# A change to a kernel

A Trainium2 kernel in raw Bass. Each change is traced through the code before it is run; then its result is given, and at the end why.

## The inputs

From the reference program:

~~~python
kernel_name = 'mk_hybrid_d1_jaxref_r4_5c62de'
~~~

The reference program's inputs, by name, type and shape:

~~~text
L0_attn_a_x: float32 [4, 512, 512]
L0_attn_a_gamma: float32 [512]
L0_attn_a_beta: float32 [512]
L0_attn_a_W1: float32 [128, 512]
L0_attn_a_b1: float32 [128]
L0_attn_a_W2: float32 [64, 128]
L0_attn_a_b2: float32 [64]
L0_attn_a_W3: float32 [1, 64]
L0_attn_a_b3: float32 [1]
L0_attn_a_Wqkv: float32 [192, 512]
L0_attn_a_bqkv: float32 [192]
L0_attn_a_Wout: float32 [512, 64]
L0_attn_a_bout: float32 [512]
L0_attn_b_W_attn: float32 [512, 1536]
L0_attn_b_W_proj: float32 [512, 512]
L0_attn_b_lambda_q1: float32 [512]
L0_attn_b_lambda_k1: float32 [512]
L0_attn_b_lambda_q2: float32 [512]
L0_attn_b_lambda_k2: float32 [512]
L0_ffn_w_gate_up: float32 [4096, 512]
L0_ffn_w_down: float32 [512, 2048]
~~~

## The kernel

This version passes the check below. Parts that the changes do not touch are left out, as marked.

~~~python
from collections import Counter
from contextlib import ExitStack
import concourse.bass as bass
from concourse import mybir
ALU = mybir.AluOpType
ACT = mybir.ActivationFunctionType
AX = mybir.AxisListType
F32 = mybir.dt.float32
F32R = mybir.dt.float32r
BF16 = mybir.dt.bfloat16
F16 = mybir.dt.float16
P = 128
B, S, D = 4, 512, 512
NT = S // P
ND = D // P
F1, F2 = 128, 64
TOPK = max(1, int(S * 0.1))
HA, KA = 32, 64
HB, HDB = 16, 16
INTER = 2048
NI = INTER // P
LN_EPS = 1e-5
LAMBDA_INIT = 0.8 - 0.6 * 1.0
MASKED = -1e30
TAKEN = -3e38
SENTINEL = 3e38
KEPT_ABOVE = -2.9e38
PAD = (-TOPK) % 8
HALVES = 6
STACK = 16 * (HALVES + 1)
class Queue:
    def __init__(self, engine):
        self.engine, self.seen = engine, {}
    def wait_ge(self, sem, value):
        if value > self.seen.get(sem.name, 0):
            self.engine.wait_ge(sem, value)
            self.seen[sem.name] = value
class Chain:
    def __init__(self, queue, sem):
        self.queue, self.sem, self.count = queue, sem, 0
    def __call__(self, instruction):
        self.count += 1
        instruction.then_inc(self.sem, 1)
        self.queue.wait_ge(self.sem, self.count)
def numbered(order):
    seen, nth = Counter(), {}
    for step in order:
        seen[step[0]] += 1
        nth[step] = seen[step[0]]
    return nth
class Core:
    pass
def build(nc, d):
    with ExitStack() as ctx:
# ... lines 55 to 57 left out
        k.pool, k.sp = Queue(nc.gpsimd), Queue(nc.sync)
        queues = (k.pe, k.dve, k.act, k.pool, k.sp)
        def signal(name):
            return ctx.enter_context(nc.semaphore(name))
        def sb(mem, name, shape, dt=F32):
            return mem.enter_context(nc.sbuf_tensor(name, shape, dt))
        k.flag, k.sb = signal, sb
        k.ps = ctx.enter_context(nc.psum_tensor("ps", [P, 8, 512], F32))
        k.x = sb(ctx, "x", [P, B * NT, D])
        k.ident = sb(ctx, "ident", [P, P])
# ... lines 68 to 82 left out
        for step in pair_order:
# ... lines 84 to 86 left out
        for queue in queues:
# ... lines 88 to 96 left out
        order = order_of_attention_a()
        k.nth = numbered(order)
        heads_stage = attention_a(k, p, a, heads_mem, k.nth)
        for n, step in enumerate(order):
# ... lines 101 to 108 left out
        for step in order[n:] + later_units():
# ... lines 110 to 113 left out
        for queue in queues:
# ... lines 115 to 117 left out
        for queue in queues:
# ... lines 119 to 123 left out
        for step in first_unit() + later_units():
            for program in ffn_stage:
                program(*step)
        k.sp.wait_ge(stored, 16 * B)
def load_root(k):
    k.act.wait_ge(k.pool_setup, IDENT_READY)
    k.nc.scalar.activation(k.root_unused[:, :], k.ident[:, 0:1], ACT.Sqrt)
def x_statistics(k, tile):
    k.dve_chain(k.nc.vector.bn_stats(k.x_stats[:, tile, :], k.x[:, tile, :]))
    k.dve_chain(k.nc.vector.bn_aggr(k.x_mv[:, tile, :], k.x_stats[:, tile, :]))
def vector_rsqrt(k, var, sd, r0, t, rs):
    k.dve_chain(k.nc.vector.reciprocal(r0, sd))
    k.dve_chain(k.nc.vector.tensor_tensor(t, r0, r0, ALU.mult))
    k.dve_chain(k.nc.vector.scalar_tensor_tensor(t, t, -0.5, var, ALU.mult, ALU.mult))
    k.dve_chain(k.nc.vector.scalar_tensor_tensor(rs, t, 1.5, r0, ALU.add, ALU.mult))
def x_rsqrt(k, var_made, sd_made, n=1, at=slice(0, B * NT)):
    k.nc.vector.tensor_scalar(k.x_var[:, at], k.x_mv[:, at, 1], LN_EPS, None, ALU.add).then_inc(var_made, 1)
    k.dve.wait_ge(var_made, n)
    k.act.wait_ge(var_made, n)
    k.nc.scalar.activation(k.x_sd[:, at], k.x_var[:, at], ACT.Sqrt).then_inc(sd_made, 1)
    k.dve.wait_ge(sd_made, n)
    vector_rsqrt(k, k.x_var[:, at], k.x_sd[:, at], k.x_r0[:, at], k.x_t[:, at], k.x_rs[:, at])
EARLY_ROWS, LATE_ROWS = slice(0, 2 * NT), slice(2 * NT, B * NT)
CHUNK = 16
CHUNKS = B * HA // CHUNK
LEAD, KEYS_AHEAD = 36, 1
FIRST = ("stats_low", "stats_high", "first_var", "first_root", "y_low", "y_high", "y_stats_low", "y_stats_high",
         "second_var", "second_root", "z_low", "z_high", "turn0", "turn1", "turn2", "turn3", "features", "row_sum",
         "largest", "turn_largest", "spread_largest", "scale", "parts", "upper_halves", "row_bias", "lower_halves")
FIRST_LATER = {0: ("x_low",), 1: ("x_high", "qk"), 3: ("values",), 5: ("qk_low",), 7: ("values_out",)}
NEXT = {8: ("stats_low",), 9: ("stats_high",), 10: ("first_var",), 13: ("first_root",), 14: ("y_low",), 15: ("y_high",),
        16: ("y_stats_low",), 17: ("y_stats_high",), 18: ("second_var", "x_low"), 20: ("x_high",),
        21: ("second_root",), 22: ("z_low",), 23: ("z_high",), 24: ("turn0",), 25: ("turn1",), 26: ("turn2",),
        27: ("turn3",), 29: ("features",), 30: ("row_sum",), 33: ("largest",), 34: ("turn_largest",),
        38: ("spread_largest",), 42: ("scale",), 43: ("parts",), 44: ("upper_halves",), 46: ("row_bias",),
        48: ("lower_halves",), 49: ("qk",), 52: ("qk_low",), 53: ("values",), 57: ("values_out",)}
N_PAIR, NG = 20, 6
def order_of_pairs():
    order = [step for part in FIRST for step in (("project", 0, part), ("split_w2",))[:1 + (part == "turn1")]]
# ... lines 163 to 168 left out
            order.append(("pair", tile, r))
# ... lines 170 to 182 left out
                order += [("project", 0, part) for part in FIRST_LATER.get(at, ())]
            if b + 1 < B:
                order += [("project", b + 1, part) for part in NEXT.get(at, ())]
    order += [("layer2", *step) for step in behind] + [("sim", B * NT - 1)]
    return order + rounds
def order_of_attention_a():
    order = [("own_keys", n) for n in range(KEYS_AHEAD)]
    side, weighted, places, last_tile = [], [], [], [("top", B * NT - 1, i) for i in range(8)]
    maxima = iter([(c, h, pair) for c in range(CHUNKS) for h in range(CHUNK) for pair in range(2)])
    def next_maxima():
        for c, h, pair in [at for at in (next(maxima, None),) if at]:
            order.append(("scores", c, h, pair))
            if pair == 0 and CHUNK * c + h + KEYS_AHEAD < CHUNKS * CHUNK:
                order.append(("own_keys", CHUNK * c + h + KEYS_AHEAD))
            if (h, pair) == (CHUNK - 1, 1):
                places.append(("place", c))
    def place():
        while places and ("scores", places[0][1], CHUNK - 1, 1) not in order[-3:]:
            order.append(places.pop(0))
    for i in range(LEAD):
        next_maxima()
        place()
        if i % 2 == 0 and 0 <= i // 2 - 2 < NT:
            order.append(("turn", 0, i // 2 - 2))
        if i == 2 * CHUNK - 4:
            order.append(("values", 0))
    for c in range(CHUNKS - 1):
        b = c // 2
        if c % 2 == 0 and b + 1 < B:
            side += [("turn", b + 1, t) for t in range(NT)]
        for i in range(2 * CHUNK):
            keys, h = divmod(i, CHUNK)
            if h % 2 == 0:
                next_maxima()
            order += [("exp", c, keys, h, 0), ("exp", c, keys, h, 1)]
            place()
            if h % 2:
                next_maxima()
            if weighted and h % 2 == 0:
                order.append(weighted.pop(0))
                if order[-1][1:] == (c - 1, 1, CHUNK // 4 - 1, 1) and c % 2 == 0:
                    side[:0] = finish_steps(b - 1)
            if h % 4 == 3:
                weighted += [("weighted", c, keys, h // 4, j) for j in range(2)]
            if side and i % 2:
                order.append(side.pop(0))
            if c == 0 and i % 4 == 2:
                order.append(last_tile.pop(0))
            if (c % 2, i) == (0, 16) and b + 1 < B:
                order.append(("values", b + 1))
            if (c, i) == (CHUNKS - 2, 4):
                order.append(("early_root",))
    beside = iter(FIRST_ROWS)
    for h in range(CHUNK):
        for keys in range(2):
            order.append(("last_exp", h, keys))
            if weighted:
                order.append(weighted.pop(0))
        order += next(beside, [])
# ... lines 242 to 248 left out
OF_HEADS = ("own_keys", "values", "turn", "scores", "place", "exp", "last_exp", "weighted", "divide", "feature",
            "project_a", "early_root")
def finish_steps(b):
    steps = []
    for t in range(NT + 2):
        if t < NT:
            steps.append(("divide", b, t))
        if 1 <= t <= NT:
            steps.append(("feature", b, t - 1))
        if t >= 2:
            steps.append(("project_a", b, t - 2))
    return steps
# ... lines 261 to 266 left out
    a.qs = sb(mem, "qs", [STACK, B, 2, S], F32R)
# ... lines 268 to 276 left out
    a.own_keys_made, a.v_aug_made, a.mask_turned, a.scores_done, a.exp_in, a.ex_made, a.weighted_done = (
        signal(n) for n in ("own_keys_made", "v_aug_made", "mask_turned", "scores_done", "exp_in", "ex_made",
                            "weighted_done"))
    a.var_made, a.sd_made = signal("ffn1_var_made"), signal("ffn1_sd_made")
    return a
class AllFree:
    def rows(self, queue):
        return
    exp_banks = keys = last_banks = exponentials = all = rows
class Freed:
    def __init__(self, a):
        self.a = a
    def rows(self, queue):
        queue.wait_ge(self.a.own_keys_made, CHUNKS * CHUNK)
        queue.wait_ge(self.a.v_aug_made, 4 * B)
        queue.wait_ge(self.a.mask_turned, NT * B)
        queue.wait_ge(self.a.scores_done, 2 * CHUNK * CHUNKS)
        queue.wait_ge(self.a.exp_in, 4 * CHUNK * (CHUNKS - 1))
    def exp_banks(self, queue):
        queue.wait_ge(self.a.ex_made, 4 * CHUNK * (CHUNKS - 1))
    def keys(self, queue):
        queue.wait_ge(self.a.exp_in, 4 * CHUNK * (CHUNKS - 1) + 2 * CHUNK)
    def last_banks(self, queue):
        queue.wait_ge(self.a.ex_made, 4 * CHUNK * (CHUNKS - 1) + 2 * CHUNK)
    def exponentials(self, queue):
        self.keys(queue)
        queue.wait_ge(self.a.weighted_done, CHUNK * CHUNKS)
    def all(self, queue):
        self.exponentials(queue)
        queue.wait_ge(self.a.x_added, B * NT)
# ... lines 307 to 370 left out
TURNS = ("turn0", "turn1", "turn2", "turn3")
TOP, LEAST = 2.0 ** 14, 1e-12
SIDE_BANKS = (4, 5)
def pairs(k, p, a):
    nc, d, ps, x = k.nc, k.d, k.ps, k.x
    pe, dve, act, pool, sp, chain = k.pe, k.dve, k.act, k.pool, k.sp, k.dve_chain
    x_dram = d["x"].rearrange("b (t p) n -> b p t n", p=P)
    def side(use):
        return SIDE_BANKS[use % 2]
    SIDE_USES = 8
    def side_free(queue, use):
        b, i = divmod(use - 2, SIDE_USES)
        if b < 0:
            return
        if i < 4:
            queue.wait_ge(p.xn_made, ND * b + i + 1)
        elif i == 4:
            queue.wait_ge(p.parts_made, b + 1)
        elif i == 5:
            queue.wait_ge(p.row_bias_made, b + 1)
        elif i == 6:
            queue.wait_ge(p.qk_split, b + 1)
        else:
            queue.wait_ge(p.v_made, b + 1)
    def turn_largest(n, bank):
        pe.wait_ge(p.largest_made, 2 * n + 1)
        nc.tensor.transpose(ps[0:1, bank, 0:P], p.largest[:, 0:1], k.ident[:, :]).then_inc(p.largest_turned, 1)
    def spread_largest(n, bank):
        pe.wait_ge(p.largest_made, 2 * n + 2)
        nc.tensor.matmul(ps[:, bank, P:P + 1], p.ones_row[:, :], p.largest_one[:, :], start=True,
                         stop=True).then_inc(p.largest_spread, 1)
    def largest_of_all(n, bank):
        dve.wait_ge(p.largest_turned, n + 1)
        nc.vector.tensor_reduce(p.largest_one[:, :], ps[0:1, bank, 0:P], AX.X, ALU.max).then_inc(p.largest_made, 1)
    def scale_of_largest(n, bank, scale):
        dve.wait_ge(p.largest_spread, n + 1)
        chain(nc.vector.tensor_scalar(scale[:, 0:1], ps[:, bank, P:P + 1], LEAST, 1.0 / TOP, ALU.max, ALU.mult))
        chain(nc.vector.reciprocal(scale[:, 0:1], scale[:, 0:1]))
        chain(nc.vector.tensor_scalar(scale[:, 1:2], scale[:, 0:1], -1.0, None, ALU.mult))
    def halves(words):
        return words.bitcast(F16).rearrange("p (s two) -> p s two", two=2)
    for t in range(NT):
        queue = nc.scalar if t % 2 else nc.sync
# ... lines 414 to 421 left out
    nc.sync.dma_start(p.b3_all[:, :], d["b3"].partition_broadcast(P)).then_inc(p.small, 16)
    sp.wait_ge(k.pool_setup, W3_ZERO)
    for half in range(2):
        nc.sync.dma_start(p.w3_slide[F2 * half:F2 * half + F2, 30 + half:31 + half], d["w3_t"]).then_inc(p.small, 16)
# ... lines 426 to 431 left out
    nc.sync.dma_start(a.wout_t[KA:KA + 1, :], d["bout"]).then_inc(a.small, 16)
    nc.gpsimd.memset(k.ident[:, :], 0.0).then_inc(k.pool_setup, 1)
    pool.wait_ge(k.pool_setup, 1)
    nc.gpsimd.affine_select(out=k.ident[:, :], in_=k.ident[:, :], compare_op=ALU.not_equal, fill=1.0, base=0,
                            pattern=[[-1, P]], channel_multiplier=1).then_inc(k.pool_setup, 1)
    pool.wait_ge(k.pool_setup, 2)
    nc.gpsimd.tensor_copy(k.ident_bf[:, :], k.ident[:, :]).then_inc(k.pool_setup, 1)
    nc.gpsimd.memset(p.w3_slide[:, :], 0.0).then_inc(k.pool_setup, 1)
    pool.wait_ge(k.pool_setup, 4)
    nc.gpsimd.memset(p.ones_row[:, :], 1.0).then_inc(k.pool_setup, 1)
    pool.wait_ge(k.pool_setup, 5)
    nc.gpsimd.memset(a.qs[96:STACK, :, :, :].bitcast(F32), 0.0).then_inc(k.pool_setup, 1)
    pool.wait_ge(k.pool_setup, 6)
    nc.gpsimd.memset(a.ks[96:STACK, :, :, :], 1.0).then_inc(k.pool_setup, 1)
    def sim_of(tile):
        return a.last_sim[:, :] if tile == B * NT - 1 else p.sim[:, tile % 2, :]
    def best_of(tile):
        return a.last_best[:, :] if tile == B * NT - 1 else p.best[:, :]
# ... lines 450 to 540 left out
    def vector(kind, *at):
# ... lines 542 to 553 left out
        elif kind == "project":
# ... lines 555 to 588 left out
            elif part == "largest":
# ... lines 590 to 594 left out
                nc.vector.tensor_tensor(p.largest[:, 0:1], p.largest[:, 0:1], p.largest[:, 1:2],
                                        ALU.max).then_inc(p.largest_made, 1)
            elif part == "spread_largest":
                largest_of_all(b + 1, side(uses + 5))
# ... lines 599 to 743 left out
    def gpsimd(kind, *at):
        if kind == "sim":
            tile, = at
            sim = sim_of(tile)
            pool.wait_ge(k.pool_setup, STACKS_EDGED)
            pool.wait_ge(a.mask_made, tile - 1)
            nc.gpsimd.memset(sim[:, S:S + PAD], SENTINEL)
            pool.wait_ge(p.sim_copied, tile + 1)
            nc.gpsimd.affine_select(out=sim[:, 0:S], in_=sim[:, 0:S], compare_op=ALU.not_equal, fill=0.0,
                                    base=(tile % NT) * P, pattern=[[-1, S]],
                                    channel_multiplier=1).then_inc(p.sim_made, 1)
    def sync(kind, *at):
        if kind == "project" and at[1] == "qk_low":
            b = at[0]
            sp.wait_ge(p.qk_split, b + 1)
            for u in range(2):
                for t, (q_src, k_src) in enumerate(((p.qk_hi, p.qk_hi), (p.qk_lo, p.qk_hi), (p.qk_hi, p.qk_lo))):
                    for dst, src, first in ((a.qs, q_src, 0), (a.ks, k_src, KA)):
                        at_u = first + 32 * u
                        nc.sync.dma_start(dst[32 * t:32 * t + 32, b, u, :].bitcast(F32),
                                          src[at_u:at_u + 32, :].bitcast(F32)).then_inc(p.stacked[b % 2], 16)
    return tensor, vector, scalar, gpsimd, sync
def attention_a(k, p, a, mem, nth):
    nc, ps, x = k.nc, k.ps, k.x
    pe, dve, act, pool, sp, chain = k.pe, k.dve, k.act, k.pool, k.sp, k.dve_chain
    sb, signal = k.sb, k.flag
    N_EX, N_KEYS = 16, 28
    EXP_BANKS, OUT_BANK, SIDE_BANK = (4, 5), 6, 7
    GROUPS = CHUNK // 4
    first_keys = sb(mem, "first_keys", [STACK, CHUNK, S], F32R)
    maxes = sb(mem, "maxes", [P, 2, NT, CHUNK])
    max_t = sb(mem, "max_t", [CHUNK, S], F32R)
# ... lines 776 to 786 left out
    scores_done, exp_in, ex_made, weighted_done = a.scores_done, a.exp_in, a.ex_made, a.weighted_done
    edges_made, mask_t_made, maxes_made, maxes_turned, max_t_made, ao_t_made = (
        signal(n) for n in ("edges_made", "mask_t_made", "maxes_made", "maxes_turned", "max_t_made", "ao_t_made"))
# ... lines 790 to 792 left out
    in_place = [signal("maxima_even"), signal("maxima_odd")]
    side_bank, side_before, users, last = {}, {}, 0, {}
    for step in nth:
        if step[0] not in ("turn", "place", "divide", "feature", "project_a"):
            continue
        bank = SIDE_BANK
        if step[0] in ("divide", "feature", "project_a") and step[1] == B - 1:
# ... lines 800 to 802 left out
    def side_free(step):
        before = side_before[step]
        if before is None:
            if side_bank[step] != SIDE_BANK:
                pe.wait_ge(ex_made, LAST_EXP)
                pe.wait_ge(k.ffn_flags["turned_by_dve"], 4)
        elif before[0] == "turn":
            pe.wait_ge(mask_t_made, nth[before])
        elif before[0] == "place":
            pe.wait_ge(max_t_made, nth[before])
        elif before[0] == "divide":
            pe.wait_ge(ao_made, nth[before])
        elif before[0] == "feature":
            pe.wait_ge(feat_made, nth[before])
        else:
            pe.wait_ge(a.x_added, nth[before])
    EDGES = GROUPS + 2
    pe.wait_ge(a.small, a.small_all)
    act.wait_ge(a.small, a.small_all)
    LAST_EXP, ROOMS = 4 * CHUNK * (CHUNKS - 1), N_EX + N_KEYS - CHUNK
    def nth_exp(c, keys, h, j):
        return 2 * (CHUNK * (2 * c + keys) + h) + j
    def own_keys(n):
        i = n % N_KEYS
        return first_keys[:, i, :] if i < CHUNK else more_keys[:, i - CHUNK, :]
    def nth_pair(h, keys):
        return LAST_EXP + 2 * h + keys
    def room(h, keys):
        i = (4 * h + 2 * keys + N_EX) % ROOMS
        return key_rooms[0][:, i - N_EX:i - N_EX + 2, :] if i >= N_EX else ex[:, i:i + 2, :]
    def values_of(c, keys, h, j):
        if c == CHUNKS - 1:
            return room(h, keys)[:, j, :]
        return ex[:, nth_exp(c, keys, h, j) % N_EX, :]
    def room_free(h, keys):
        i = 4 * h + 2 * keys
        if i >= ROOMS:
            group, t = divmod(i - ROOMS, 16)
            act.wait_ge(weighted_done, LAST_EXP // 4 + 4 * group + t % 4 + 2)
        elif i >= N_KEYS - CHUNK:
            act.wait_ge(weighted_done, LAST_EXP // 4)
    def tensor(kind, *at):
        step = (kind, *at)
# ... lines 846 to 852 left out
                                        k.ident_bf[:, :])
            s.then_inc(mask_turned, 1)
        elif kind == "scores":
            c, h, pair = at
            b, u, n = c // 2, c % 2, CHUNK * c + h
            pe.wait_ge(own_keys_made, n + 1)
            pe.wait_ge(maxes_made, 2 * n + pair - 1)
            if h == 0:
                pe.wait_ge(a.mask_made, NT * b + NT)
                for t in range(2 * pair, 2 * pair + 2):
                    nc.tensor.matmul(ps[:, t, :], k.ident_bf[:, :], a.mask[:, NT * b + t, :], start=True, stop=True)
            for t in range(2 * pair, 2 * pair + 2):
                s = nc.tensor.matmul(ps[:, t, :], a.qs[:, b, u, t * P:t * P + P], own_keys(n),
                                     start=False, stop=True, skip_group_check=True)
            s.then_inc(scores_done, 1)
        elif kind == "place":
            c, = at
            pe.wait_ge(maxes_made, 2 * CHUNK * (c + 1))
            side_free(step)
            for t in range(NT):
                s = nc.tensor.transpose(ps[0:CHUNK, SIDE_BANK, t * P:t * P + P], maxes[:, c % 2, t, :], k.ident[:, :])
            s.then_inc(maxes_turned, 1)
        elif kind == "exp":
            c, keys, h, j = at
            b, u, n, t, i = c // 2, c % 2, CHUNK * c + h, 2 * keys + j, nth_exp(*at)
            pe.wait_ge(in_place[c % 2], 16 * (c // 2 + 1))
            pe.wait_ge(ex_made, i - 1)
            if h == 0:
                pe.wait_ge(mask_t_made, NT * b + NT)
                nc.tensor.matmul(ps[:, EXP_BANKS[j], :], k.ident_bf[:, :], mask_t[:, b % 2, t, :], start=True,
                                 stop=True)
            nc.tensor.matmul(ps[:, EXP_BANKS[j], :], own_keys(n)[:, t * P:t * P + P], a.qs[:, b, u, :],
                             start=False, stop=True, skip_group_check=True).then_inc(exp_in, 1)
        elif kind == "last_exp":
            h, keys = at
            c, n = CHUNKS - 1, CHUNK * (CHUNKS - 1) + h
            pe.wait_ge(in_place[c % 2], 16 * (c // 2 + 1))
            pe.wait_ge(maxes_made, 2 * CHUNK * CHUNKS)
            if not key_rooms:
                key_mem.close()
                key_rooms.append(sb(mem, "key_rooms", [P, N_KEYS - CHUNK, S]))
            if h == 0:
                pe.wait_ge(mask_t_made, NT * B)
                for t in range(2 * keys, 2 * keys + 2):
                    nc.tensor.matmul(ps[:, t, :], k.ident_bf[:, :], mask_t[:, (B - 1) % 2, t, :], start=True, stop=True)
            else:
                pe.wait_ge(ex_made, nth_pair(h - 1, keys) + 1)
            for t in range(2 * keys, 2 * keys + 2):
                s = nc.tensor.matmul(ps[:, t, :], own_keys(n)[:, t * P:t * P + P], a.qs[:, B - 1, 1, :],
# ... lines 902 to 928 left out
        elif kind == "feature":
            b, t = at
            pe.wait_ge(ao_made, nth["divide", b, t])
            side_free(step)
            nc.tensor.transpose(ps[0:KA, side_bank[step], 0:P], ao[:, t % 2, :, :].rearrange("p h e -> p (h e)"),
                                k.ident[:, :]).then_inc(ao_turned, 1)
        elif kind == "project_a":
            b, t = at
            pe.wait_ge(feat_made, nth["feature", b, t])
            pe.wait_ge(edges_made, EDGES)
            side_free(step)
            nc.tensor.matmul(ps[:, side_bank[step], :], ao_feat[:, t % 2, :], a.wout_t[:, :], start=True,
                             stop=True).then_inc(out_done, 1)
    def vector(kind, *at):
        step = (kind, *at)
        if kind == "early_root":
            dve.wait_ge(a.x_added, 2 * NT)
            x_rsqrt(k, a.var_made, a.sd_made, 1, EARLY_ROWS)
        elif kind == "scores":
            c, h, pair = at
            dve.wait_ge(scores_done, 2 * (CHUNK * c + h) + pair + 1)
            dve.wait_ge(maxes_turned, c - 1)
            nc.vector.tensor_reduce(maxes[:, c % 2, 2 * pair:2 * pair + 2, h], ps[:, 2 * pair:2 * pair + 2, :], AX.X,
                                    ALU.max).then_inc(maxes_made, 1)
            if at == (0, 8, 0):
                nc.vector.memset(ps[:, OUT_BANK, :], 0.0).then_inc(bank_zero, 1)
        elif kind == "divide":
            b, t = at
            sums = ps[:, side_bank[step], 0:2 * P].rearrange("p (u c r) -> p u c r", u=2, r=32)
            parts = sums[:, :, :, 0:3 * GROUPS].rearrange("p u c (g e) -> p u c g e", e=3)
            den = r_den[:, :].rearrange("p (u g c) -> p u c g", u=2, c=4)
            out = ao[:, t % 2, :, :].rearrange("p (u g c) e -> p u c g e", u=2, c=4)
            dve.wait_ge(sums_turned, nth[step])
            dve.wait_ge(ao_made, nth[step] - 1)
            dve.wait_ge(ao_turned, nth[step] - 2)
            chain(nc.vector.reciprocal(den, parts[:, :, :, :, 2]))
            for e in range(2):
                s = nc.vector.tensor_tensor(out[:, :, :, :, e], parts[:, :, :, :, e], den, ALU.mult)
            s.then_inc(ao_made, 1)
        elif kind == "project_a":
            b, t = at
            dve.wait_ge(out_done, nth[step])
            nc.vector.tensor_tensor(x[:, NT * b + t, :], x[:, NT * b + t, :], ps[:, side_bank[step], :],
                                    ALU.add).then_inc(a.x_added, 1)
            dve.wait_ge(a.x_added, nth[step])
            x_statistics(k, NT * b + t)
    def scalar(kind, *at):
        step = (kind, *at)
        if kind == "turn":
            b, t = at
            act.wait_ge(mask_turned, nth[step])
            act.wait_ge(exp_in, nth_exp(2 * (b - 1), 0, 0, 0))
            nc.scalar.activation(mask_t[:, b % 2, t, :], ps[:, SIDE_BANK, 0:S // 2].bitcast(BF16),
                                 ACT.Copy).then_inc(mask_t_made, 1)
        elif kind == "place":
            c, = at
            act.wait_ge(maxes_turned, c + 1)
            if c > 0:
                act.wait_ge(in_place[(c - 1) % 2], 16 * ((c - 1) // 2 + 1))
            nc.scalar.activation(max_t[:, :], ps[0:CHUNK, SIDE_BANK, :], ACT.Copy,
                                 scale=-1.0).then_inc(max_t_made, 1)
        elif kind == "exp":
            c, keys, h, j = at
            i = nth_exp(*at)
            if i >= N_EX:
                act.wait_ge(weighted_done, 2 * ((i - N_EX) // 8) + j + 1)
            act.wait_ge(exp_in, i + 1)
            nc.scalar.activation(ex[:, i % N_EX, :], ps[:, EXP_BANKS[j], :], ACT.Exp,
                                 scale=2.0 ** -0.5).then_inc(ex_made, 1)
        elif kind == "last_exp":
            h, keys = at
            room_free(h, keys)
# ... lines 1001 to 1003 left out
        elif kind == "weighted" and at[1:] == (1, GROUPS - 1, 1):
            c = at[0]
            act.wait_ge(weighted_done, 4 * GROUPS * (c + 1))
            if c >= 3:
                act.wait_ge(sums_turned, nth["divide", (c - 3) // 2, NT - 1])
            nc.scalar.activation(ao_t[:, c % 3, :], ps[:, OUT_BANK, :], ACT.Copy).then_inc(ao_t_made, 1)
        elif kind == "feature":
            b, t = at
            act.wait_ge(ao_turned, nth[step])
            nc.scalar.activation(ao_feat[0:KA, t % 2, :], ps[0:KA, side_bank[step], 0:P],
                                 ACT.Copy).then_inc(feat_made, 1)
    def gpsimd(kind, *at):
        if kind == "values":
# ... lines 1017 to 1037 left out
            if n >= N_KEYS:
                before, h_before = divmod(n - N_KEYS, CHUNK)
                pool.wait_ge(exp_in, nth_exp(before, 1, h_before, 1) + 1)
            nc.gpsimd.tensor_scalar(own_keys(n), a.ks[:, c // 2, c % 2, :], a.own_step[:, h:h + 1], None,
                                    ALU.mult).then_inc(own_keys_made, 1)
            own_keys_so_far[0] = n + 1
    own_keys_so_far = [0]
    def v_aug_so_far(n):
        before = list(nth)[:list(nth).index(("own_keys", n))]
        return 4 * sum(step[0] == "values" for step in before)
    def sync(kind, *at):
        if kind == "place":
            c, = at
            sp.wait_ge(max_t_made, c + 1)
            sp.wait_ge(scores_done, 2 * CHUNK * (c + 1))
            nc.sync.dma_start(a.qs[96:STACK, c // 2, c % 2, :].bitcast(F32),
                              max_t[:, :].bitcast(F32)).then_inc(in_place[c % 2], 16)
    return tensor, vector, scalar, gpsimd, sync
def of_group(values, g):
    if len(values.shape) == 5:
        values = values.rearrange("p w t h e -> p (w t) h e")
    return values.rearrange("p t (u g c) e -> p (t u) g c e", u=2, c=4)[:, :, g]
OC = 2
CHUNKS = NI // OC
PAIRS = B // 2
UNITS_F = PAIRS * NI
A_PLACE = {1: 0, 2: 1, 4: 2, 5: 3, 6: 4, 7: 5, 3: 6}
PRODUCTS = (1, 6, 5, 2, 7, 3, 4)
LAST_PRODUCTS = (1, 5, 6, 3, 7, 2, 4)
OPERANDS = (1, 2, 3, 8, 6, 5, 7, 4)
LOW_BY_POOL = (3, 7)
def plain(s):
    return s % NI == 0
def plain_to(s):
    return s // NI + 1
def products_of(s):
    return (11, 21, 12, 22) if plain(s) else PRODUCTS if s < UNITS_F - 1 else LAST_PRODUCTS
class Since:
    def __init__(self, queue, before):
        self.queue, self.before = queue, before
    def wait_ge(self, sem, value):
        if value > 0:
            self.queue.wait_ge(sem, value + self.before.get(sem.name, 0))
def split(s):
    return [("split", s, part) for part in ((0, 1) if plain(s) else (2, 0, 1))] if s < UNITS_F else []
def load_up(s):
    return [("load_up", s)] if s < UNITS_F else []
def behind(s):
    steps = [("split_down", s)] + [("load_down", s + 2)] * (s + 2 < UNITS_F)
    return steps + [("sums", s + 2)] * (0 < s < UNITS_F - 2 and not plain(s + 2))
FIRST_ROWS = ([("load_up", 0), ("load_down", 0), ("load_up", 1), ("load_down", 1)], [*split(0), *load_up(2), ("norm", 0)],
              *([("turned", 0, f)] for f in range(ND)), [("norm", 1)], *([("turned", 1, f)] for f in range(ND)),
              [("difference", 0, 1)], [("difference", 0, 2)])
FIRST_UNIT = (
# ... lines 1092 to 1096 left out
def first_tail():
    return [("difference", 0, 3), ("operand", 0, 7)] + behind(0)
def first_unit():
    order = [("root", 0), ("load_up", 0), ("load_down", 0), ("load_up", 1), ("load_down", 1)] + split(0) + load_up(2)
    order += [("norm", 0)] + [("turned", 0, f) for f in range(ND)] + [("sums", 1)]
    order += [("operand", 0, 1), ("operand", 0, 2)] + split(1) + load_up(3)
    order += [("norm", 1), ("product", 0, 11)] + [("turned", 1, f) for f in range(ND)] + [("product", 0, 21)]
    order += [("operand", 0, 3), ("operand", 0, 8), ("sums", 2), ("product", 0, 12), ("product", 0, 22)]
    order += [("difference", 0, 1), ("difference", 0, 2), ("operand", 0, 6), ("operand", 0, 5), ("gate_low", 0),
              ("gate_high", 0), ("inner_high", 0)]
    return order + first_tail()
def later_units():
    order, held = [], [[("difference", 0, 4)], [("operand", 0, 4)], [("inner_low", 0), ("low_high", 0), ("low_low", 0)]]
# ... lines 1110 to 1129 left out
        after = {n: [("operand", 1, 8 if n == 4 else n)] if s == NI - 1 else [] for n in (1, 2, 3, 4)}
# ... lines 1131 to 1143 left out
def feed_forward(k, name, stored, mem, freed, var_made, sd_made):
    nc, d, ps, x = k.nc, k.d, k.ps, k.x
    pe, dve, act, pool, sp = (Since(queue, k.ffn_before) for queue in (k.pe, k.dve, k.act, k.pool, k.sp))
    WU = ND * 2 * OC * P
    out_dram = d["out"].rearrange("b (t p) n -> b p t n", p=P)
    def signal(part):
        if part not in k.ffn_flags:
            k.ffn_flags[part] = k.flag(f"ffn_{part}")
        return k.ffn_flags[part]
# ... lines 1153 to 1180 left out
    first = k.sb(mem, name + "_first", [P, 2, S])
# ... lines 1182 to 1188 left out
    def products_before(s):
        return 7 * s - 3 * plain_to(s - 1) if s > 0 else 0
    def products_to(s, n):
        return products_before(s) + products_of(s).index(n) + 1
    def sevens_to(s):
        return s + 1 - plain_to(s)
    def parts_to(s, part):
        before = 3 * s - plain_to(s - 1) if s else 0
        return before + (part + 1 if plain(s) else (2, 0, 1).index(part) + 1)
    def last_part(s):
        return parts_to(s, 1)
    def place(n):
        return 3 if n == 8 else n - 1
    def bank_x(s):
        return ps[:, 3 * (s % 2), :]
    def bank_y(s):
        return ps[:, 3 * (s % 2) + 1, :]
    def bank_z(s):
        return ps[:, 3 * (s % 2) + 2, :]
    def nth_down(c, b, t):
        return 2 * NT * c + NT * (1 - b) + t
    def turn_bank(b, f):
        return (6 if b > 1 else 4) + f % 2
    def hi_of(p, n):
        return 8 * p + OPERANDS.index(n) + 1
    def wait_for_low(queue, p, n):
        of_dve, of_pool = by_queue
        if n in LOW_BY_POOL:
            queue.wait_ge(lo_by_pool, len(of_pool) * p + of_pool.index(n) + 1)
        else:
            queue.wait_ge(lo_by_dve, len(of_dve) * p + of_dve.index(n) + 1)
    def wait_for_turned(queue, b, halves):
        queue.wait_ge(by_act, 2 * b + halves)
        queue.wait_ge(by_dve, 2 * b + halves)
    def operands_made(queue, p):
        queue.wait_ge(operand_hi, 8 * p + 8)
        queue.wait_ge(lo_by_dve, 6 * p + 6)
        queue.wait_ge(lo_by_pool, 2 * p + 2)
    def parts_of(s, part):
        i = s % 2
        tiles = 2 if plain(s) else 1
        at = (slice(0, 2), slice(2, 2 + tiles), slice(3, 7))[part]
        to = [halves[:, i, at].rearrange("p i h n -> p (i h) n") for halves in (a_hi, a_lo)]
        source = (raw_up[:, i, :, 0, :], raw_up[:, i, ND - 2 * tiles:ND, 1, :], sums.rearrange("p i h n -> p (i h) n"))[part]
        return source, *to
# ... lines 1234 to 1308 left out
    def vector(kind, *at):
# ... lines 1310 to 1358 left out
        elif kind == "second_sum":
# ... lines 1360 to 1362 left out
            dve.wait_ge(gate_sum_made, sevens_to(s) - 1)
            nc.vector.tensor_tensor(second[:, :], first[:, s % 2, :], bank_y(s), ALU.add).then_inc(second_made, 1)
        elif kind == "fifth_sum":
            s, = at
            dve.wait_ge(product_done, products_to(s, 5))
            dve.wait_ge(up_high_made, sevens_to(s) - 1)
            nc.vector.tensor_tensor(fifth[:, :], first[:, s % 2, :], bank_z(s), ALU.add).then_inc(fifth_made, 1)
        elif kind == "up_high":
            s, = at
# ... lines 1372 to 1392 left out
        elif kind == "up_low":
# ... lines 1394 to 1396 left out
            dve.wait_ge(in_made, 2 * s)
            nc.vector.tensor_tensor(up_0[:, :], first[:, s % 2, :], bank_y(s), ALU.add).then_inc(up_low_made, 1)
        elif kind == "inner_low":
            s, = at
# ... lines 1401 to 1410 left out
        elif kind in ("low_high", "low_low"):
# ... lines 1412 to 1428 left out
    def scalar(kind, *at):
        if kind == "split":
# ... lines 1431 to 1437 left out
            act.wait_ge(product_done, products_before(s - 1))
            nc.scalar.activation(hi, source, ACT.Copy).then_inc(w_hi_made, 1)
        elif kind == "split_down":
            s, = at
# ... lines 1442 to 1444 left out
            nc.scalar.activation(d_hi[:, s // 2 % 2, s % 2, :], raw_down[:, s % 2, :],
                                 ACT.Copy).then_inc(down_hi_made, 1)
        elif kind == "turned" and at[1] % 2 == 0:
            b, f = at
            freed.rows(act)
            act.wait_ge(z_turned, ND * b + f + 1)
            if b > 1:
                operands_made(act, 0)
            nc.scalar.activation(z_t[:, b % 2, f, :], ps[:, turn_bank(b, f), :], ACT.Copy).then_inc(by_act, 1)
        elif kind == "operand":
            p, n = at
# ... lines 1456 to 1462 left out
            elif p:
                act.wait_ge(product_done, products_to(NI * p - 1, 4 if n == 8 else n))
            nc.scalar.activation(b_hi[:, place(n)], operand_of[n], ACT.Copy).then_inc(operand_hi, 1)
        elif kind == "first_copy":
            s, = at
            act.wait_ge(product_done, products_to(s, 1))
            act.wait_ge(inner_low_made, s - 1)
            nc.scalar.activation(first[:, s % 2, :], bank_x(s), ACT.Copy).then_inc(first_made, 1)
        elif kind == "gate_low":
            s, = at
# ... lines 1473 to 1485 left out
        elif kind in ("inner_high", "inner_low"):
# ... lines 1487 to 1490 left out
            act.wait_ge(down_done, 2 * NT * (s // 2))
            nc.scalar.activation(in_hi[:, b, s % 2, :], inner[:, :], ACT.Copy).then_inc(in_hi_made, 1)
    def gpsimd(kind, *at):
        if kind == "sums":
# ... lines 1495 to 1528 left out
    def sync(kind, *at):
        if kind == "load_up":
            s, = at
            freed.rows(sp)
            c, o = s % NI // OC, s % OC
            if s > 1:
                sp.wait_ge(w_lo_made, last_part(s - 2))
            up = d["w_ffn"][c][:, 0:WU].rearrange("p (f g o n) -> p f g o n", f=ND, g=2, o=OC)
            nc.sync.dma_start(raw_up[:, s % 2], up[:, :, :, o, :]).then_inc(up_loaded[s % 2], 16)
        elif kind == "load_down":
            s, = at
            c, o = s % NI // OC, s % OC
            sp.wait_ge(down_lo_made, s - 1)
            nc.sync.dma_start(raw_down[:, s % 2, :], d["w_ffn"][c][:, WU + o * D:WU + o * D + D]).then_inc(
                down_loaded[s % 2], 16)
        elif kind == "down" and stored and at[0] % CHUNKS == CHUNKS - 1 and at[2] == NT - 1:
            c, b, t = at
            batch = 2 * (c // CHUNKS) + b
            sp.wait_ge(x_added, nth_down(c, b, t) + 1)
            nc.sync.dma_start(out_dram[batch], x[:, NT * batch:NT * batch + NT, :]).then_inc(stored, 16)
    k.ffn_before = ended = {}
# ... lines 1550 to 1560 left out
HU = 4
UNITS_B = HB // HU
UNITS = B * UNITS_B
TILES, LAG = HU * NT, 6
def order_of_attention_b():
    order, side, light, divisions, due, half_done, held = [], [], [], [], [], [], []
    def norms(b):
        return [("norm_b", b, t) for t in range(NT)]
    def turned_steps(b):
        return [("turn_b", b, f) for f in range(ND)] + [("values_b", b, t) for t in range(NT)]
    def divide(n, piece, m):
        order.append(("divide_b", n, piece))
        if n % UNITS_B == UNITS_B - 1 and piece % 2:
            held.append((m + 2, ("project_b", n // UNITS_B, piece // 2)))
# ... lines 1575 to 1581 left out
        step = side.pop(0)
        if step[0] in ("values_b", "product_b", "project_b"):
# ... lines 1584 to 1599 left out
    def query_key_steps(n):
        return [("product_b", n, 0), ("product_b", n, 1), ("send_b", n)]
# ... lines 1602 to 1616 left out
    rows, own, sums = iter(()), iter(()), iter(())
# ... lines 1618 to 1673 left out
def attention_b(k):
    nc, d, ps, x = k.nc, k.d, k.ps, k.x
    pe, dve, act, pool, sp, chain = k.pe, k.dve, k.act, k.pool, k.sp, k.dve_chain
    signal = k.flag
    ROWS, N_EX, N_OUT, SCALE = 97, 10, UNITS_B + 1, HDB ** -0.5
    O1_BANKS, O2_BANKS, SUM_BANK, SIDE = (0, 1, 2), (3, 4), 5, (6, 7)
    LAST_BANKS = O1_BANKS + O2_BANKS[:1]
    order = order_of_attention_b()
    nth = numbered(order)
# ... lines 1683 to 1686 left out
    qk_done, hi_made, lo_made, max_in, max_made, maxes_turned, max_t_made = (
        signal(n) for n in ("qkb_done", "hi_made", "lo_made", "max_in", "max_made", "maxes_turned_b", "max_t_made_b"))
    exp_in, ex_made, ex_added, ex_added_last, weighted_done, out_sums, sums_done, sums_made = (
        signal(n) for n in ("exp_in_b", "ex_made_b", "ex_added", "ex_added_last", "weighted_done_b", "out_sums",
                            "sums_done", "sums_made"))
# ... lines 1692 to 1695 left out
    in_place = [signal("maxima_b_even"), signal("maxima_b_odd")]
    var_made, sd_made = signal("attn_b_var_made"), signal("attn_b_sd_made")
    side_bank, side_before, last = {}, {}, {}
    for step in order:
        if step[0] in ("turn_b", "place_b", "sums_b") or (
                step[0] in ("values_b", "product_b", "project_b") and step[3] == 0):
# ... lines 1702 to 1706 left out
    def side_free(key):
        before = side_before[key]
        if before is None:
            return
        if before[0] == "turn_b":
            pe.wait_ge(zt_made, nth[before])
        elif before[0] == "values_b":
            pe.wait_ge(vb_made, NT * before[1] + before[2] + 1)
        elif before[0] == "product_b":
            pe.wait_ge(lo_made, 2 * before[1] + before[2] + 1)
        elif before[0] == "place_b":
            pe.wait_ge(max_t_made, before[1] + 1)
        elif before[0] == "sums_b":
            pe.wait_ge(sums_made, before[1] + 1)
        else:
            pe.wait_ge(x_added, NT * before[1] + before[2] + 1)
    with ExitStack() as mem:
# ... lines 1724 to 1738 left out
        maxes = sb(mem, "maxes_b", [P, 2, HU, NT])
        max_t = sb(mem, "max_t_b", [HU, 2, S], F32R)
# ... lines 1741 to 1747 left out
        halves = nc.dram_tensor("halves", (2, 2, P, 2, S), F32).ap()
# ... lines 1749 to 1758 left out
        def tile_at(n, t, g):
            return TILES * n + HU * t + g
        def ex_free(i):
            n, j = divmod(i - N_EX, TILES)
            t, g = divmod(j, HU)
            if n < 0:
                return
            act.wait_ge(weighted_done, NT * n + t + 1)
            if n < UNITS - 1:
                act.wait_ge(ex_added, (TILES - HU) * n + HU * max(t - 1, 0) + g + 1)
            elif g < HU // 2:
                act.wait_ge(ex_added_last, HU // 2 * max(t - 1, 0) + g + 1)
            else:
                act.wait_ge(ex_added, (TILES - HU) * n + HU // 2 * (max(t - 1, 0) - 1) + g + 1)
        def add_exponentials(queue, engine, done, n, t, g, heads, before):
            i = tile_at(n, t, g)
            queue.wait_ge(ex_made, i + 1)
            if t == 1:
                queue.wait_ge(sums_done, n)
            if t == 0:
                return
            if t > 1:
                queue.wait_ge(done, before + heads * (t - 2) + g % heads + 1)
            first = ex[:, tile_at(n, 0, g) % N_EX, :] if t == 1 else ex_sum[:, g, :]
            engine.tensor_tensor(ex_sum[:, g, :], first, ex[:, i % N_EX, :], ALU.add).then_inc(done, 1)
        def tensor(kind, *at):
            step = (kind, *at)
# ... lines 1786 to 1830 left out
            elif kind == "place_b":
# ... lines 1832 to 1834 left out
                for t in range(NT):
                    s = nc.tensor.transpose(ps[0:HU, side_bank[step], t * P:t * P + P], maxes[:, n % 2, :, t],
                                            k.ident[:, :])
                s.then_inc(maxes_turned, 1)
            elif kind == "exp_b":
                n, t, g = at
                i = tile_at(n, t, g)
                pe.wait_ge(in_place[n % 2], 16 * HU * (n // 2 + 1))
                pe.wait_ge(ex_made, i + 1 - len(O2_BANKS))
                nc.tensor.matmul(ps[:, O2_BANKS[i % 2], :], k_stack[:, n % 3, g, t * P:t * P + P],
# ... lines 1845 to 1896 left out
        def vector(kind, *at):
# ... lines 1898 to 1924 left out
            elif kind == "max_b":
                n, j = at
                g, t = divmod(j, NT)
                i = TILES * n + j
                dve.wait_ge(maxes_turned, n - 1)
                dve.wait_ge(max_in, i + 1)
                nc.vector.tensor_reduce(maxes[:, n % 2, g, t:t + 1], ps[:, O1_BANKS[i % 3], :], AX.X,
# ... lines 1932 to 2010 left out
        def gpsimd(kind, *at):
            if kind == "exp_b" and (at[0] < UNITS - 1 or at[2] >= HU // 2):
                n = at[0]
                add_exponentials(pool, nc.gpsimd, ex_added, *at, HU if n < UNITS - 1 else HU // 2, (TILES - HU) * n)
        def sync(kind, *at):
            if kind == "send_b":
                n, = at
                w = n % 3
                sp.wait_ge(lo_made, 2 * n + 2)
                sp.wait_ge(exp_in, TILES * (n - 2))
                sp.wait_ge(ones_made, 2)
                for half, part in enumerate((hi, lo)):
                    nc.sync.dma_start(halves[n % 2, half], part[:, :, :].bitcast(F32)).then_inc(halves_sent[n % 2], 16)
                sp.wait_ge(halves_sent[n % 2], 16 * 2 * (n // 2 + 1))
                for r, (q_half, k_half) in enumerate(((0, 0), (1, 0), (0, 1))):
                    for stack, half, i in ((q_stack, q_half, 0), (k_stack, k_half, 1)):
                        nc.sync.dma_start(stack[32 * r:32 * r + 32, w, :, :].bitcast(F32),
                                          halves[n % 2, half, :, i, :].rearrange("(g p) s -> p g s",
                                                                                 g=HU)).then_inc(stacked[w], 16)
            elif kind == "load_projection":
                nc.sync.dma_start(w_proj[:, :, :], d["wb_proj"]).then_inc(proj_weights, 16)
        for step in order:
# ... lines 2033 to 2037 left out
    def of(name):
        return np.asarray(inputs["L0_" + name])
    def feature_major(w):
        return w.T.reshape(ND, P, -1).transpose(1, 0, 2)
# ... lines 2042 to 2073 left out
def kernel(**inputs):
    import concourse.bacc as bacc
    from concourse.bass_utils import run_bass_kernel_spmd
    arrays = {"in_" + name: v for name, v in layout(inputs).items()}
    nc = bacc.Bacc("TRN2", target_bir_lowering=False, num_devices=1)
    d = {name[3:]: nc.dram_tensor(name, v.shape, mybir.dt.from_np(v.dtype), kind="ExternalInput").ap()
         for name, v in arrays.items()}
    d["out"] = nc.dram_tensor("out", (B, S, D), F32, kind="ExternalOutput").ap()
    build(nc, d)
    return run_bass_kernel_spmd(nc, [arrays], core_ids=[0]).results[0]["out"]
~~~

## The check

Each version is built for the chip and then run in the instruction-level simulator with its race detector on. The run must end, and the outputs must be finite and agree with the reference within bounds. A version can fail by a data race, a semaphore race, a deadlock, NaN or inf, wrong values, a read of memory that it has not written, or a refusal by the build. The simulator fills memory that was never written with NaN and refuses most reads of bytes that still belong to an earlier tile. The race detector takes semaphore waits and drains, with what follows from them, as order. Queue order serves between TensorE's matmuls and transposes, except in the row-tile case below; on another engine it does not order a compute instruction's write after an earlier compute instruction's read, whatever the distance. It also counts as data races, when nothing orders them, two engines on one PSUM bank and 32-partition quadrant, reads included; two matmuls from different row tiles of one tiling mode into one bank and quadrant; and two Pool instructions in which different Q7 cores both read or both write the same 16 partitions, the cores being counted from each operand's start partition. A wait on an engine's compute instruction covers its earlier compute instructions. Most reads of SBUF or PSUM bytes last written under another tensor's name are refused, padding included.

## Change 1, to the kernel above

~~~diff
--- before.py
+++ after.py
@@ -146,7 +146,8 @@
 EARLY_ROWS, LATE_ROWS = slice(0, 2 * NT), slice(2 * NT, B * NT)
 CHUNK = 16
 CHUNKS = B * HA // CHUNK
-LEAD, KEYS_AHEAD = 36, 1
+LEAD, KEYS_AHEAD = 24, 1
+FIRST_PLACES = ((0, 8), (8, 13), (13, 16))
 FIRST = ("stats_low", "stats_high", "first_var", "first_root", "y_low", "y_high", "y_stats_low", "y_stats_high",
          "second_var", "second_root", "z_low", "z_high", "turn0", "turn1", "turn2", "turn3", "features", "row_sum",
          "largest", "turn_largest", "spread_largest", "scale", "parts", "upper_halves", "row_bias", "lower_halves")
@@ -192,19 +193,20 @@
     def next_maxima():
         for c, h, pair in [at for at in (next(maxima, None),) if at]:
             order.append(("scores", c, h, pair))
+            places.extend(("place", 0, *part) for part in FIRST_PLACES[:-1] if (c, h, pair) == (0, part[1] - 1, 1))
             if pair == 0 and CHUNK * c + h + KEYS_AHEAD < CHUNKS * CHUNK:
                 order.append(("own_keys", CHUNK * c + h + KEYS_AHEAD))
             if (h, pair) == (CHUNK - 1, 1):
-                places.append(("place", c))
+                places.append(("place", c, *(FIRST_PLACES[-1] if c == 0 else (0, CHUNK))))
     def place():
-        while places and ("scores", places[0][1], CHUNK - 1, 1) not in order[-3:]:
+        while places and ("scores", places[0][1], places[0][3] - 1, 1) not in order[-3:]:
             order.append(places.pop(0))
     for i in range(LEAD):
         next_maxima()
         place()
         if i % 2 == 0 and 0 <= i // 2 - 2 < NT:
             order.append(("turn", 0, i // 2 - 2))
-        if i == 2 * CHUNK - 4:
+        if i == CHUNK:
             order.append(("values", 0))
     for c in range(CHUNKS - 1):
         b = c // 2
@@ -218,6 +220,8 @@
             place()
             if h % 2:
                 next_maxima()
+            if c == 0 and i % 8 in (2, 5, 7):
+                next_maxima()
             if weighted and h % 2 == 0:
                 order.append(weighted.pop(0))
                 if order[-1][1:] == (c - 1, 1, CHUNK // 4 - 1, 1) and c % 2 == 0:
@@ -226,7 +230,7 @@
                 weighted += [("weighted", c, keys, h // 4, j) for j in range(2)]
             if side and i % 2:
                 order.append(side.pop(0))
-            if c == 0 and i % 4 == 2:
+            if c in (1, 2) and i % 8 == 2:
                 order.append(last_tile.pop(0))
             if (c % 2, i) == (0, 16) and b + 1 < B:
                 order.append(("values", b + 1))
@@ -820,6 +824,13 @@
     pe.wait_ge(a.small, a.small_all)
     act.wait_ge(a.small, a.small_all)
     LAST_EXP, ROOMS = 4 * CHUNK * (CHUNKS - 1), N_EX + N_KEYS - CHUNK
+    places = [step for step in nth if step[0] == "place"]
+    placed = {step: 16 * sum(before[1] % 2 == step[1] % 2 for before in places[:i + 1]) for i, step in enumerate(places)}
+    def maxima_placed(c, h):
+        step = next(step for step in places if step[1] == c and step[2] <= h < step[3])
+        return in_place[c % 2], placed[step]
+    def maxima_turned(c):
+        return max([nth[step] for step in places if step[1] == c], default=0)
     def nth_exp(c, keys, h, j):
         return 2 * (CHUNK * (2 * c + keys) + h) + j
     def own_keys(n):
@@ -862,20 +873,21 @@
                 for t in range(2 * pair, 2 * pair + 2):
                     nc.tensor.matmul(ps[:, t, :], k.ident_bf[:, :], a.mask[:, NT * b + t, :], start=True, stop=True)
             for t in range(2 * pair, 2 * pair + 2):
-                s = nc.tensor.matmul(ps[:, t, :], a.qs[:, b, u, t * P:t * P + P], own_keys(n),
+                s = nc.tensor.matmul(ps[:, t, :], a.qs[0:96, b, u, t * P:t * P + P], own_keys(n)[0:96, :],
                                      start=False, stop=True, skip_group_check=True)
             s.then_inc(scores_done, 1)
         elif kind == "place":
-            c, = at
-            pe.wait_ge(maxes_made, 2 * CHUNK * (c + 1))
+            c, first, end = at
+            pe.wait_ge(maxes_made, 2 * CHUNK * c + 2 * end)
             side_free(step)
             for t in range(NT):
-                s = nc.tensor.transpose(ps[0:CHUNK, SIDE_BANK, t * P:t * P + P], maxes[:, c % 2, t, :], k.ident[:, :])
+                s = nc.tensor.transpose(ps[0:end - first, SIDE_BANK, t * P:t * P + P], maxes[:, c % 2, t, first:end],
+                                        k.ident[:, :])
             s.then_inc(maxes_turned, 1)
         elif kind == "exp":
             c, keys, h, j = at
             b, u, n, t, i = c // 2, c % 2, CHUNK * c + h, 2 * keys + j, nth_exp(*at)
-            pe.wait_ge(in_place[c % 2], 16 * (c // 2 + 1))
+            pe.wait_ge(*maxima_placed(c, h))
             pe.wait_ge(ex_made, i - 1)
             if h == 0:
                 pe.wait_ge(mask_t_made, NT * b + NT)
@@ -886,7 +898,7 @@
         elif kind == "last_exp":
             h, keys = at
             c, n = CHUNKS - 1, CHUNK * (CHUNKS - 1) + h
-            pe.wait_ge(in_place[c % 2], 16 * (c // 2 + 1))
+            pe.wait_ge(*maxima_placed(c, h))
             pe.wait_ge(maxes_made, 2 * CHUNK * CHUNKS)
             if not key_rooms:
                 key_mem.close()
@@ -947,7 +959,7 @@
         elif kind == "scores":
             c, h, pair = at
             dve.wait_ge(scores_done, 2 * (CHUNK * c + h) + pair + 1)
-            dve.wait_ge(maxes_turned, c - 1)
+            dve.wait_ge(maxes_turned, maxima_turned(c - 2))
             nc.vector.tensor_reduce(maxes[:, c % 2, 2 * pair:2 * pair + 2, h], ps[:, 2 * pair:2 * pair + 2, :], AX.X,
                                     ALU.max).then_inc(maxes_made, 1)
             if at == (0, 8, 0):
@@ -981,11 +993,12 @@
             nc.scalar.activation(mask_t[:, b % 2, t, :], ps[:, SIDE_BANK, 0:S // 2].bitcast(BF16),
                                  ACT.Copy).then_inc(mask_t_made, 1)
         elif kind == "place":
-            c, = at
-            act.wait_ge(maxes_turned, c + 1)
-            if c > 0:
-                act.wait_ge(in_place[(c - 1) % 2], 16 * ((c - 1) // 2 + 1))
-            nc.scalar.activation(max_t[:, :], ps[0:CHUNK, SIDE_BANK, :], ACT.Copy,
+            c, first, end = at
+            act.wait_ge(maxes_turned, nth[step])
+            if nth[step] > 1:
+                before = places[nth[step] - 2]
+                act.wait_ge(in_place[before[1] % 2], placed[before])
+            nc.scalar.activation(max_t[0:end - first, :], ps[0:end - first, SIDE_BANK, :], ACT.Copy,
                                  scale=-1.0).then_inc(max_t_made, 1)
         elif kind == "exp":
             c, keys, h, j = at
@@ -1047,11 +1060,10 @@
         return 4 * sum(step[0] == "values" for step in before)
     def sync(kind, *at):
         if kind == "place":
-            c, = at
-            sp.wait_ge(max_t_made, c + 1)
-            sp.wait_ge(scores_done, 2 * CHUNK * (c + 1))
-            nc.sync.dma_start(a.qs[96:STACK, c // 2, c % 2, :].bitcast(F32),
-                              max_t[:, :].bitcast(F32)).then_inc(in_place[c % 2], 16)
+            c, first, end = at
+            sp.wait_ge(max_t_made, nth[kind, c, first, end])
+            nc.sync.dma_start(a.qs[96 + first:96 + end, c // 2, c % 2, :].bitcast(F32),
+                              max_t[0:end - first, :].bitcast(F32)).then_inc(in_place[c % 2], 16)
     return tensor, vector, scalar, gpsimd, sync
 def of_group(values, g):
     if len(values.shape) == 5:
~~~

### Trace

1. The hunks in order.
 - `LEAD` goes from 36 to 24, and `FIRST_PLACES` cuts chunk 0 into heads 0-7, 8-12 and 13-15.
 - `next_maxima`/`place`: place steps become `("place", c, first, end)`, and `values` 0 moves to i = 16.
 - The c = 0 loop gets extra maxima at i % 8 in (2, 5, 7). The `top` steps of the last tile move to c = 1 and 2.
 - New helpers `places`, `placed`, `maxima_placed`, `maxima_turned` count over `in_place` and `maxes_turned`.
 - `scores` matmuls read rows 0:96 of `a.qs` and of the keys.
 - PE `place` transposes columns `first:end` of `maxes` into `SIDE_BANK` 7.
 - PE `exp` and `last_exp` wait for `maxima_placed(c, h)`.
 - DVE `scores` waits for `maxima_turned(c - 2)`.
 - ACT `place` copies `end - first` rows into `max_t`.
 - SP `place` writes `a.qs[96 + first:96 + end, ...]` and drops the `scores_done` wait.

2. Step counts. Chunk 0 formerly got 36 score steps in the lead. Now it gets 24, plus 12 extra (3 of every 8 over 32 values of i), so the total agrees. The `top` steps run at i = 2, 10, 18, 26 in each of c = 1 and c = 2, which is 8, matching the list of 8. Tile 15's mask is first needed by the `turn` steps of batch 3 (issued at c = 4), which come well after c = 2. `values` 0 at i = 16 precedes the first `weighted` step. These close. Part of `order_of_attention_a` is left out, but only its tail, from within the loop of the last exponentials on.

3. Own keys. Does `own_keys(28)` stall on an exponential not yet issued? It waits `exp_in` for `nth_exp(0, 1, 0, 1) + 1` = 34, which is reached at i = 16. It is placed behind score item 55 = (1, 11, 0). By the end of i the items number about 24 + i + 3i/8, so 55 comes at i of about 22. The exponentials at i = 16 are already queued, so there is no cycle.

4. Scores on 96 rows. Rows 96-111 of `qs` were zeroed by `memset(a.qs[96:STACK...])` and contributed zero to the scores before. Dropping them keeps the sum. Both operands start at partition 0 with 96 rows. The read no longer touches rows 96-111, so removing `sp.wait_ge(scores_done, ...)` leaves no score read against the DMA's write.

5. Maxima of chunk 0. Can DVE overwrite columns being transposed? Place (0, 0, 8) waits `maxes_made` 16 and reads columns 0-7, while later DVE writes go to columns 8 onward. Place (0, 8, 13) waits 26 and place (0, 13, 16) waits 32. Chunk 2 reuses slot 0 and waits `maxes_turned` 3, the count of the third place. Chunk 3 waits 4. The columns are disjoint or ordered.

6. `max_t`. ACT place 2 waits `in_place[0]` 16 and place 3 waits 32, so the buffer is not overwritten under a DMA. `placed` for chunk 0 is 16, 32, 48, and for chunk 2 is 64. Each DMA starts only after ACT has seen the previous place's DMA complete, so a count of 16 or 32 can only come from the intended DMAs. There is no semaphore race here. The transposes write PSUM partitions 0:8, 0:5 and 0:3 of bank 7, and ACT reads the same ranges. `side_free` takes the generic `nth[before]` and stays valid.

7. The DMA against the exponentials. The PE line kept by the diff is `nc.tensor.matmul(ps[:, EXP_BANKS[j], :], own_keys(n)[:, t * P:t * P + P], a.qs[:, b, u, :], ...)`. It reads all 112 rows, 96-111 included, whichever head it serves. Before the change a single DMA filled all sixteen rows and every exponential of the chunk waited for it. Now head h waits only for its own piece. Does any exponential for heads 0-7 run beside the second DMA, which writes rows 104-108 of `a.qs[:, 0, 0, :]`?

8. Order by hand. The lead issues items 1-24, ending with (0, 11, 1).
 - At i = 0, item 25 = (0, 12, 0), then exp h = 0.
 - At i = 1, exp h = 1, then item 26 = (0, 12, 1), which appends place (0, 8, 13) to the list.
 - At i = 2, item 27, its own keys, and two exps for h = 2. The last three entries no longer hold (0, 12, 1), so place (0, 8, 13) is issued. Item 28 follows.
 - At i = 3, 4 and 5, exps h = 3, 4, 5, and items 29 to 32. Item 32 is (0, 15, 1).
 - At i = 6, exp h = 6, then place (0, 13, 16). Then i = 7 issues exp h = 7.

9. Edges between these. Exps h = 0-2 precede the second place's transpose on PE. The chain `maxes_turned` 2, ACT copy, `max_t_made` 2, SP puts them before the DMA, since a wait on an engine's compute instruction covers its earlier compute instructions. Exp h = 3 is issued after that transpose. Its waits are `in_place[0]` at 16, met by the first DMA, and `ex_made` at i - 1 = 5. The latter covers ACT's earlier copy for place 2, which only lets SP start the DMA and says nothing of its completion. SP waits solely for `max_t_made` 2, which does not cover exp h = 3. `mask_t_made` concerns h = 0 alone. Hence the DMA write of rows 104-108 and the read by exp h = 3 are ordered in neither direction. Exps h = 4-6 are in the same position until ACT's third place waits for `in_place[0]` 32.

10. The third piece repeats the pattern. Its DMA writes rows 109-111. Exp h = 7 waits for 16, and exps h = 8-12 wait for 32, none for 48. Numerically the overlap may be harmless: if `own_step` is zero for the other heads' rows, old zeros and new finite maxima both multiply to zero. The setup of `own_step` is left out. Harmless values do not remove the conflicting access. The Trainium skill's DMA page makes the full semaphore increment the only proof that data landed, and PE has no such wait here.

11. Other places. Chunks c > 0 have one piece (0, 16), so every exp waits for the whole stack. `last_exp` uses chunk 7, also whole. Operand starts are legal: the transposes, the copies into `max_t` and their PSUM outputs start at partition 0, and the DMA targets partitions 104 and 109 directly.

12. Weighing. Counts, slots, semaphore values and shapes close. The partial placement does not, because the reader spans all sixteen extra rows while its wait covers eight. This holds on every schedule, as no edge exists. The expected first failure is a data race on `qs` between SP's second placement DMA and the PE exponential matmuls of heads 3-6 in chunk 0.

Verdict before the run: it fails with a data race (chance of passing: 6 in 100).

### Result

The version failed with a data race.

~~~text
RaceCondition: Single-core race (core 0)
WRITE(qs) without proper synchronization with prior op READ(qs) which is PE instruction #12564, but this WRITE is only synchronized with PE instructions through #12560. The current op is SDMA packets on HWDGE queue of SP (qSPDynamicHW) engines 0,1,2,3,4 (#71 on engine 0).
Prior Instruction I-21201 :  PE Matmult wait:S[ex_made]>=6 out=[dt.float32@ps_set+2560:[[4096, 128], [1, 512]]] in=[dt.float32r@qs_set:[[4096, 112], [1, 512]], dt.float32r@first_keys_set+1664:[[8192, 112], [1, 128]]] start_tensor_calc=False stop_tensor_calc=True tile_size=(128, 128) tile_position=(0, 0)  update:S[exp_in]++1
Current Instruction I-21191 :  SP DMACopy wait:S[max_t_made]>=2 out=[dt.float32@qs_set+425984:[[4096, 5], [1, 512]]] in=[dt.float32@max_t_set:[[512, 5], [1, 512]]] queue=qSPDynamicHW mode=Copy oob_is_err=True cce_op=AluOpType.bypass single_packet=False ant_dge_precooked=False  update:S[maxima_even]+=16
~~~

## Trying a fix

Steps 7 to 9 found this: PE #12564, `ex_made` >= 6, is exp h = 3 of chunk 0, reading 112 rows of `qs`; the DMA at `max_t_made` >= 2 writes five, 104-108. Step 10's third piece needs the same cure: read only rows the awaited pieces filled.

~~~diff
--- before.py
+++ after.py
@@ -830,4 +830,6 @@
         step = next(step for step in places if step[1] == c and step[2] <= h < step[3])
         return in_place[c % 2], placed[step]
+    def rows_placed(c, h):
+        return 96 + next(step[3] for step in places if step[1] == c and step[2] <= h < step[3])
     def maxima_turned(c):
         return max([nth[step] for step in places if step[1] == c], default=0)
@@ -894,5 +896,6 @@
                 nc.tensor.matmul(ps[:, EXP_BANKS[j], :], k.ident_bf[:, :], mask_t[:, b % 2, t, :], start=True,
                                  stop=True)
-            nc.tensor.matmul(ps[:, EXP_BANKS[j], :], own_keys(n)[:, t * P:t * P + P], a.qs[:, b, u, :],
+            rows = rows_placed(c, h)
+            nc.tensor.matmul(ps[:, EXP_BANKS[j], :], own_keys(n)[0:rows, t * P:t * P + P], a.qs[0:rows, b, u, :],
                              start=False, stop=True, skip_group_check=True).then_inc(exp_in, 1)
         elif kind == "last_exp":
~~~

Heads 0-7 read rows 0:104, heads 8-12 rows 0:109 and heads 13-15 all 112, each behind waits of 16, 32 and 48, so no exponential reads a row that a pending DMA writes. Later chunks keep 112. The values hold if `own_step`, whose setup is left out, is zero on the rows that these slices omit. The remaining risk is a second fault, in the moved steps, that the race hid. Chance of passing: 85 in 100.

The patched version passed the check.

The run confirms the patch: no race remains and the values agree, though the patched version was not run on a chip. It cures the fault, since each matmul now reads only rows that its wait covers, and gives up neither an overlap nor a part of the change. Later chunks and `last_exp` have one whole piece and need no mending. That the omitted rows weigh zero was a guess at the left-out `own_step`; the pass makes it likely.

## Why change 1 failed

The rule is in the check's statement: only waits and drains, with what follows from them, order a DMA's write after a PE read. In the passing kernel one DMA filled all sixteen rows, and `pe.wait_ge(in_place[c % 2], 16 * (c // 2 + 1))` held every exponential behind it.

On a chip the overlap is real, but values are likely unharmed. Full rows in the kernel before the change and 104 rows in the patched version both pass for heads 0-7, so the omitted rows seem to carry zero weight. `own_step` is not printed.

The trace in hindsight. The forecast was right. Steps 7 and 8 decided it, with the finding of step 9 that no wait of these exponentials shows the second DMA complete.

Steps 9 and 12 undercount. "Exps h = 4-6 are in the same position" and "heads 3-6" should extend to head 7. Its waits are `in_place[0]` 16 and `ex_made` 13 and 14, and ACT issues its third place only after its fourteenth exponential, so none covers the second DMA.

Step 9 also errs where it says that `ex_made` at 5 covers ACT's copy for place 2. ACT issues that copy after its sixth exponential, so neither 5 nor the 6 in the message covers it. The verdict does not depend on this, as the copy would not show the DMA complete either.

Step 2 misassigns the lead: chunk 0 has only 32 score steps, so the former 36 were those and the first four of chunk 1. The total of 24 plus 12 still agrees.

The other recounted numbers hold: item 55, 34, 16/32/48/64, rows 104-108.

Step 10's zero weights rested on the left-out `own_step`. The pass of the patched version makes them likely for the omitted rows. The second overlap, on rows 109-111, was not run separately; the patched slices remove it too.

To carry over. When one transfer that fills an operand is split into pieces with a wait each, check every row in every reader's slice: either a wait must place the read after the piece that fills the row, or that piece must be ordered after the read, as for heads 0-2 here. This holds even where the row is multiplied by zero.
